# A change to a kernel

A Trainium2 kernel in raw Bass. Each change is traced through the code before it is run; then its result is given, and at the end why.

## The inputs

From the reference program:

~~~python
kernel_name = 'mk_gnn_ffn_d1_gnn_r32_80f084'
~~~

The reference program's inputs, by name, type and shape:

~~~text
x: float32 [3125, 256]
src: int32 [53125]
dst: int32 [53125]
edge_attr_16: float32 [53125, 16]
L0_gnn_ee_w1: float32 [5, 16, 256]
L0_gnn_ee_b1: float32 [5, 256]
L0_gnn_ee_w2: float32 [5, 256, 256]
L0_gnn_ee_b2: float32 [5, 256]
L0_gnn_eps: float32 [5]
L0_gnn_mlp_w1: float32 [5, 256, 512]
L0_gnn_mlp_b1: float32 [5, 512]
L0_gnn_bn1_g: float32 [5, 512]
L0_gnn_bn1_b: float32 [5, 512]
L0_gnn_mlp_w2: float32 [5, 512, 256]
L0_gnn_mlp_b2: float32 [5, 256]
L0_gnn_bn_g: float32 [5, 256]
L0_gnn_bn_b: float32 [5, 256]
L0_ffn_sW1: float32 [256, 256]
L0_ffn_sb1: float32 [256]
L0_ffn_sW2: float32 [256, 128]
L0_ffn_sb2: float32 [128]
L0_ffn_sW3: float32 [128, 256]
L0_ffn_sb3: float32 [256]
L0_ffn_eW1: float32 [4, 256, 128]
L0_ffn_eb1: float32 [4, 128]
L0_ffn_eW2: float32 [4, 128, 64]
L0_ffn_eb2: float32 [4, 64]
L0_ffn_eW3: float32 [4, 64, 256]
L0_ffn_eb3: float32 [4, 256]
L0_ffn_gW: float32 [256, 4]
L0_ffn_gb: float32 [4]
~~~

## The kernel

This version passes the check below. Parts that the changes do not touch are left out, as marked.

~~~python
import concourse.bass as bass
from concourse import mybir
from contextlib import ExitStack
F32 = mybir.dt.float32
F32R = mybir.dt.float32r
I32 = mybir.dt.int32
ALU = mybir.AluOpType
ACT = mybir.ActivationFunctionType
AX = mybir.AxisListType.X
ds = bass.ds
N, D, DE, L, E = 3125, 256, 16, 5, 53125
D2 = 2 * D
TP = 125
NT = N // TP
EC = E // TP
GS = 256
NG = (E + NT * (GS - 1)) // GS
UN = 8
NIT = NG // UN
assert NG % UN == 0 and N == NT * TP and E == EC * TP
RW = 2 + DE
SRC, DST, ATT = 0, 1, 2
EPS = 1e-5
BIG = 3.0e38
CH = [(t, min(4, NT - t)) for t in range(0, NT, 4)]
NCH = len(CH)
# ... lines 27 to 29 left out
TAIL = GS
Q = 4
BLK = 128 * Q
NBLK = -(-(E + TAIL) // (2 * BLK)) * 2
EP = NBLK * BLK
ATT_B = [(b, min(8, NBLK - b)) for b in range(0, NBLK, 8)]
FULL = E // BLK
FULL_P, REST = (E - FULL * BLK) // Q, E % Q
assert REST > 0
V_B1, V_G1, V_BB1, V_B2, V_G2, V_BB2, V_EPS, V_FLOOR, NV = 0, 4, 8, 12, 14, 16, 18, 19, 20
NE, EH1, EH2, SH1, SH2 = 4, 128, 64, 256, 128
class Link:
    def __init__(self, eng, sem, base=0):
        self.eng, self.sem, self.base, self.n = eng, sem, base, 0
# ... lines 44 to 47 left out
def gnn_moe_kernel(nc, x, src, dst, edge_attr, ee_w1, ee_b1, ee_w2, ee_b2, eps, mlp_w1, mlp_b1,
# ... lines 49 to 51 left out
    with ctx:
        def sb(name, shape, dt=F32):
            return ctx.enter_context(nc.sbuf_tensor(name, shape, dt))
        def sem(name):
            return ctx.enter_context(nc.semaphore(name))
        rec = nc.dram_tensor("edge_records", [E, RW], F32, kind="Internal").ap()
        ends_d = nc.dram_tensor("edge_ends", [E + TAIL, 2], F32, kind="Internal").ap()
        attr_t = nc.dram_tensor("attributes_t", [4 * DE, EP], F32, kind="Internal").ap()
        table = nc.dram_tensor("node_table", [N, D], F32, kind="Internal").ap()
        h = sb("h", [128, NT, D])
        agg = sb("agg", [128, NT, D])
# ... lines 63 to 66 left out
        node_tab = u_flat[:, 0:NT * D].rearrange("p (t d) -> p t d", d=D)
        yT = u_flat[:, 0:2 * N].rearrange("p (f n) -> p f n", f=2)
        ATT_W = NBLK * Q * DE
        att_all = u_flat[:, 0:ATT_W].rearrange("p (b q w) -> p b q w", q=Q, w=DE)
# ... lines 71 to 78 left out
        w1_high = sb("w1_high", [128, 1])
        w1_low = sb("w1_low", [128, 1])
        vec_all = sb("vec_all", [128, L, NV])
        vec = sb("vec", [128, NV])
# ... lines 83 to 98 left out
        first_edge = sb("first_edge", [1, NG], I32)
# ... lines 100 to 110 left out
        carve.at = 0
# ... lines 112 to 115 left out
        KA = 4 * DE + 2
        w1_raw = sb("w1_raw", [KA, D])
        w1_h = sb("w1_h", [KA, D], F32R)
        w1_l = sb("w1_l", [KA, D], F32R)
        w1_s = sb("w1_s", [KA, D], F32R)
        w2_raw = sb("w2_raw", [128, 2, D])
        w2_h = sb("w2_h", [128, 2, D], F32R)
        w2_l = sb("w2_l", [128, 2, D], F32R)
        b2_all = sb("b2_all", [128, D])
        m1 = sb("m1", [128, 2, D2])
        m2 = sb("m2", [128, 4, D])
        at = sb("at", [KA, UN, GS], F32R)
        meta = sb("meta", [128, UN, 2, 2], I32)
# ... lines 129 to 139 left out
        mv = sb("mv", [128, NT, 2])
        st_ln = sb("st_ln", [128, NT, 6])
        r_a, r_b, r_y, r_t, r_s, r_o = (sb(f"r{k}", [128, NT]) for k in range(6))
# ... lines 143 to 165 left out
        ps = ctx.enter_context(nc.psum_tensor("ps", [128, 8, 512], F32))
        edges_in, x_in, vec_in, moe_in = sem("edges_in"), sem("x_in"), sem("vec_in"), sem("moe_in")
        consts, pool_own = sem("consts"), sem("pool_own")
        zeros_made, parts_made, parts_summed = sem("zeros_made"), sem("parts_made"), sem("parts_summed")
        flag_made, groups_made, groups_summed = sem("flag_made"), sem("groups_made"), sem("groups_summed")
        ended_made, ended_summed = sem("ended_made"), sem("ended_summed")
# ... lines 172 to 184 stand in the diff
        at_in = [sem(f"at_in{b}") for b in range(UN)]
        meta_in = [sem(f"meta_in{b}") for b in range(UN)]
        gathered = [sem(f"gathered{b}") for b in range(4)]
        mm1, mm2, mm3 = sem("mm1"), sem("mm2"), sem("mm3")
        hid_high, hid_low, e_out = sem("hid_high"), sem("hid_low"), sem("e_out")
        msg_high, msg_low, picked, added = sem("msg_high"), sem("msg_low"), sem("picked"), sem("added")
        z_tr, z_ev0, z_ev1 = sem("z_tr"), sem("z_ev0"), sem("z_ev1")
        u_mm, u_ev, bn1_ready = sem("u_mm"), sem("u_ev"), sem("bn1_ready")
        v_made, z2_mm, z2_ev, bn2_ready = sem("v_made"), sem("z2_mm"), sem("z2_ev"), sem("bn2_ready")
        zn_made, zn_tr = sem("zn_made"), sem("zn_tr")
        xr_in, y_made, y_tr, y_ev0, y_ev1 = sem("xr_in"), sem("y_made"), sem("y_tr"), sem("y_ev0"), sem("y_ev1")
# ... lines 196 to 199 left out
        def rsqrt(link, dve, var, rows, n, asked):
            a, b, y, t = (r[0:rows, 0:n] for r in (r_a, r_b, r_y, r_t))
            link(nc.vector.tensor_scalar(a, var, EPS, None, ALU.add))
            nc.vector.reciprocal(b, a).then_inc(sqrt_ask, 1)
            dve.wait_ge(sqrt_done, asked)
            link(nc.vector.tensor_tensor(t, y, y, ALU.mult))
            link(nc.vector.tensor_tensor(t, t, a, ALU.mult))
            link(nc.vector.tensor_scalar(t, t, -0.5, 1.5, ALU.mult, ALU.add))
            link(nc.vector.tensor_tensor(y, y, t, ALU.mult))
            return y
# ... lines 210 to 216 stand in the diff
            dve.wait_ge(link.sem, link.base + link.n)
            for t in range(NT):
# ... lines 219 to 245 stand in the diff
            return att_all[:, b0:b0 + nb, :, :].rearrange("p b q w -> p (b q) w").unsqueeze(2)\
                .to_broadcast([128, nb * Q, 2, DE])
# ... lines 248 to 253 stand in the diff
                sp.dma_start(dst_i, dst.rearrange("(p c) -> p c", p=TP)).then_inc(edges_in, 16)
                sp.dma_start(dst_next[0:TP - 1, :], dst[EC:E].rearrange("(p c) -> p c", c=EC)[:, 0:1])\
                    .then_inc(edges_in, 16)
# ... lines 257 to 262 stand in the diff
                    def stage_att(k, b):
                        sp.dma_start(stage[0:TP, b, :, ATT:RW], att_p[:, ds(k * SB, SB), :])\
# ... lines 265 to 271 left out
                    sp.wait_ge(scattered[0], NSB // 2 * 16 * SB)
                    stage_att(NSB - 1, 0)
# ... lines 274 to 288 stand in the diff
                       (gW_s[:, :, :], gW.rearrange("(k p) e -> p k e", p=128)),
                       (gb_s[:, :], gb.unsqueeze(0).to_broadcast([128, NE])),
# ... lines 291 to 293 left out
                       (b_out[0:1, :], sb3.unsqueeze(0)),
                       (b_out[1:1 + NE, :], eb3)]
                for e in range(NE):
                    half = slice((e % 2) * EH2, (e % 2 + 1) * EH2)
                    moe += [(eW1_s[:, e, :, :], eW1[e, :, :].rearrange("(k p) f -> p k f", p=128)),
                            (eW2_s[:, e, half], eW2[e, :, :]),
                            (eW3_s[half, e // 2, :], eW3[e, :, :]),
# ... lines 301 to 307 stand in the diff
                sp.wait_ge(ends_out, 32)
            @block.gpsimd
            def _(pool):
                gp = nc.gpsimd
                gp.memset(lower[:, :], 1.0).then_inc(pool_own, 1)
                gp.memset(ones[:, :], 1.0).then_inc(pool_own, 1)
                gp.memset(ident[:, :], 0.0).then_inc(pool_own, 1)
                gp.memset(sel[:, :, :], 0.0).then_inc(pool_own, 1)
                pool.wait_ge(pool_own, 4)
                gp.affine_select(out=ident[:, :], in_=ident[:, :], compare_op=ALU.not_equal, fill=1.0,
                                 base=0, pattern=[[-1, 128]], channel_multiplier=1).then_inc(consts, 1)
                gp.affine_select(out=lower[:, :], in_=lower[:, :], compare_op=ALU.is_gt, fill=0.0,
                                 base=0, pattern=[[1, 128]], channel_multiplier=-1).then_inc(consts, 1)
                gp.affine_select(out=sel[:, :, :].rearrange("p q (r c) -> p q r c", r=2),
                                 in_=sel[:, :, :].rearrange("p q (r c) -> p q r c", r=2),
                                 compare_op=ALU.not_equal, fill=1.0, base=1,
                                 pattern=[[2, 2], [1, 2], [0, EH2]], channel_multiplier=-1).then_inc(consts, 1)
                gp.iota(iota_n[:, :], pattern=[[1, TP]], base=0, channel_multiplier=0,
                        allow_small_or_imprecise_dtypes=True).then_inc(consts, 1)
                gp.iota(part_id[:, :], pattern=[[0, 1]], base=0, channel_multiplier=1,
                        allow_small_or_imprecise_dtypes=True).then_inc(consts, 1)
                gp.iota(g_iota[:, :], pattern=[[1, NG]], base=0, channel_multiplier=0,
                        allow_small_or_imprecise_dtypes=True).then_inc(consts, 1)
                branch = is_unsorted(pool)
                with pool.If(branch):
                    def scatter(k, b, turn):
                        pool.wait_ge(staged, 3 * (k + 1))
                        pool.wait_ge(staged_att[b], 16 * turn)
                        pool.sem_inc(pool_pace)
                        for c in range(SB):
                            gp.indirect_dma_start(
                                rec, bass.IndirectOffsetOnAxis(ap=stage_ix[0:TP, b, c:c + 1], axis=0),
                                stage[0:TP, b, c, :], None).then_inc(scattered[b], 16)
                    with pool.Fori(0, NSB // 2) as i:
# ... lines 342 to 347 stand in the diff
                act.dma_start(ends_d[E:E + TAIL, :].unsqueeze(0), pad).then_inc(ends_out, 16)
                branch = is_unsorted(act)
                with act.If(branch):
                    act.wait_ge(places_made, 1)
                    def stage_block(k, b):
                        cols = ds(k * SB, SB)
                        o = stage[0:TP, b, :, :]
                        nc.scalar.copy(o[:, :, DST], dst_f[:, cols]).then_inc(staged, 1)
                        nc.scalar.copy(o[:, :, SRC].bitcast(I32), src_i[:, cols]).then_inc(staged, 1)
                        nc.scalar.copy(stage_ix[0:TP, b, :], place_i[:, cols]).then_inc(staged, 1)
# ... lines 358 to 364 left out
                    stage_block(NSB - 1, 0)
                with act.Else():
# ... lines 367 to 376 stand in the diff
                        nc.scalar.copy(hl_of(k, half)[..., 0:DE].bitcast(F32R), raw_of(k, half)).then_inc(att_high, 1)
                def evacuate(k):
                    b, (b0, nb) = k % 2, ATT_B[k]
# ... lines 380 to 396 left out
            def _(dve):
# ... lines 398 to 400 left out
                vc.memset(att_all[:, FULL:NBLK, :, :], 0.0).then_inc(zeros_made, 1)
                link(vc.memset(pad[:, :, SRC], 0.0))
                vc.memset(pad[:, :, DST], float(2 * N)).then_inc(zeros_made, 1)
                vc.memset(at[4 * DE:KA, :, :].bitcast(F32), 1.0).then_inc(d_pre, 1)
# ... lines 405 to 413 left out
                vc.tensor_reduce(breaks[0:TP, 0:1], bucket[:, 0:EC - 1], AX, ALU.add).then_inc(d_pre, 1)
# ... lines 415 to 426 left out
                vc.tensor_tensor(tile_part[0:TP, 1:NT], upto[0:TP, 1:NT], upto[0:TP, 0:NT - 1],
                                 ALU.subtract).then_inc(parts_made, 1)
# ... lines 429 to 456 left out
                with dve.If(branch):
# ... lines 458 to 465 left out
                    chain(vc.tensor_tensor(offset[0:TP, :], offset[0:TP, :], ps[0:TP, 2, 0:NT], ALU.add))
                    chain(vc.tensor_tensor(offset[0:TP, 1:NT], offset[0:TP, 1:NT], ps[0:TP, 6, 0:NT - 1], ALU.add))
                    for b in range(NT):
                        chain(vc.tensor_scalar(mask, bucket, float(b), None, ALU.is_equal))
                        chain(vc.tensor_tensor_scan(prefix, ones_c, mask, 0.0, ALU.mult, ALU.add))
                        chain(vc.tensor_scalar(prefix, prefix, offset[0:TP, b:b + 1], None, ALU.add))
# ... lines 472 to 483 stand in the diff
                        hl = hl_of(k, half)
                        vc.tensor_tensor(hl[..., DE:2 * DE], raw_of(k, half), hl[..., 0:DE], ALU.subtract)\
                            .then_inc(att_low, 1)
            @block.tensor
            def _(pe):
                pe.wait_ge(parts_made, 2)
                pe.wait_ge(consts, 6)
                nc.tensor.matmul(ps[0:NT, 0, 0:1], tile_part[0:TP, :], ones[0:TP, 0:1], start=True, stop=True)
                nc.tensor.matmul(ps[0:1, 1, 0:1], breaks[:, 0:1], ones[:, 0:1], start=True, stop=True)
                nc.tensor.matmul(ps[:, 2, 0:NT], lower[:, :], tile_part[:, :], start=True, stop=True)
                nc.tensor.matmul(ps[:, 6, 0:NT], ones[0:TP, :], upto[0:TP, :], start=True, stop=True)\
                    .then_inc(parts_summed, 1)
                pe.wait_ge(groups_made, 1)
                nc.tensor.matmul(ps[0:NT, 3, 0:1], lower[0:NT, 0:NT], groups[:, :], start=True, stop=True)\
                    .then_inc(groups_summed, 1)
                pe.wait_ge(ended_made, 1)
                nc.tensor.matmul(ps[:, 4, 0:NG], slack_b[:, :], ended[:, :], start=True, stop=True)
                nc.tensor.matmul(ps[:, 5, 0:NG], ones[0:NT, :], ended[:, :], start=True, stop=True)\
                    .then_inc(ended_summed, 1)
                for k, (b0, nb) in enumerate(ATT_B):
                    b = k % 2
                    pe.wait_ge(att_low, 2 * k + 2)
                    if k >= 2:
                        pe.wait_ge(att_ev, k - 1)
                    for r in range(nb // 2):
                        for q in range(Q):
                            last = nc.tensor.transpose(ps[:, 4 * b + r, q * 128:(q + 1) * 128],
                                                       att_hl[:, b, r * Q + q, :], ident[:, :])
                    last.then_inc(att_tr, 1)
        def groups_loop(eng, step):
            for b in range(UN):
                step(b, 0, b)
            with eng.Fori(1, NIT - 1) as i:
                for b in range(UN):
                    step(i * UN + b, i, b)
            for b in range(UN):
                step((NIT - 1) * UN + b, NIT - 1, b)
        def is_past(g, k):
# ... lines 522 to 567 stand in the diff
                        pool.wait_ge(e_out, l * NG + g + 1)
                        pool.sem_inc(pool_pace)
                        for j in range(2):
                            nc.gpsimd.indirect_dma_start(
                                e_sb[:, b % 4, j, :], None, table,
                                bass.IndirectOffsetOnAxis(ap=meta[:, b, j, SRC:SRC + 1], axis=0),
                                compute_op=ALU.add).then_inc(gathered[b % 4], 16)
# ... lines 575 to 580 stand in the diff
                for f in range(2):
                    act.wait_ge(z2_mm, l * NCH * 2 + c * 2 + f + 1)
                    nc.scalar.activation(z2[:, f, t0 * TP:t0 * TP + n], ps[:, (c % 2) * 2 + f, 0:n], ACT.Identity,
                                         bias=vec[:, V_B2 + f:V_B2 + f + 1]).then_inc(z2_ev, 1)
# ... lines 585 to 596 stand in the diff
                            act.wait_ge(mm2, l * NG + g - 1)
                        nc.scalar.activation(hid_h[:, b, :, :].rearrange("p a c -> p (a c)"), ps[:, b, :],
                                             ACT.Relu).then_inc(hid_high, 1)
                    def evacuate(g, i, b):
                        act.wait_ge(mm2, l * NG + g + 1)
                        if is_past(g, 4):
# ... lines 603 to 605 left out
                    def message_high(g, turn4, b):
# ... lines 607 to 609 left out
                        nc.scalar.activation(msg_h[:, b % 2, :, :], e_sb[:, b % 4, :, :], ACT.Relu)\
                            .then_inc(msg_high, 1)
# ... lines 612 to 614 left out
                    def step(g, i, b):
                        if has(g, 1):
                            hidden_high(g + 1, (b + 1) % 2)
                        if is_past(g, GATHER_LAG):
                            bb = (b - GATHER_LAG) % UN
                            back = 0 if b >= GATHER_LAG else 1
                            t4 = (turns4(g - GATHER_LAG) if isinstance(g, int)
                                  else l * (NG // 4) + (i - back) * 2 + bb // 4 + 1)
                            message_high(g - GATHER_LAG, t4, bb)
                        evacuate(g, i, b)
# ... lines 625 to 640 stand in the diff
                        n = nt * TP
                        if c >= 2:
                            act.wait_ge(z2_mm, l * NCH * 2 + (c - 1) * 2)
                        for f in range(4):
                            nc.scalar.activation(v[:, c % 2, f, 0:n], u[:, f, t0 * TP:t0 * TP + n], ACT.Relu,
# ... lines 646 to 656 left out
            def bn_affine(link, dve, n, v_g, v_b, asked, ready):
                y = rsqrt(link, dve, mv[:, 0:n, 1], 128, n, asked)
                link(nc.vector.tensor_tensor(r_s[:, 0:n], y, vec[:, v_g:v_g + n], ALU.mult))
                link(nc.vector.tensor_tensor(r_t[:, 0:n], mv[:, 0:n, 0], r_s[:, 0:n], ALU.mult))
                nc.vector.tensor_tensor(r_o[:, 0:n], vec[:, v_b:v_b + n], r_t[:, 0:n], ALU.subtract)\
                    .then_inc(ready, 1)
# ... lines 663 to 684 stand in the diff
                            out=hid_l[:, b, :, :].rearrange("p a c -> p (a c)"), in0=ps[:, b, :], scalar=0.0,
                            in1=hid_h[:, b, :, :].rearrange("p a c -> p (a c)").bitcast(F32), op0=ALU.max,
                            op1=ALU.subtract).then_inc(hid_low, 1)
                    def message_low(g, turn, b):
                        dve.wait_ge(meta_in[b], turn * 16)
# ... lines 690 to 695 left out
                        p.then_inc(picked, 1)
                        dve.wait_ge(msg_high, l * NG + g + 1)
                        vc.scalar_tensor_tensor(
# ... lines 699 to 701 left out
                            op1=ALU.subtract).then_inc(msg_low, 1)
                    def add_sums(g, b):
                        t = dve.value_load(group_tile[0:1, ds(g, 1)], min_val=0, max_val=NT - 1)
# ... lines 705 to 716 stand in the diff
                            message_low(g - GATHER_LAG, l * NIT + i - back + 1, bb)
                        if is_past(g, LAG_A):
                            add_sums(g - LAG_A, (b - LAG_A) % UN)
                    groups_loop(dve, step)
                    for k in range(NG - GATHER_LAG, NG + LAG_A - GATHER_LAG):
                        if k < NG:
# ... lines 723 to 734 stand in the diff
                    link(last)
                    dve.sem_inc(dve_pace)
                    for f in range(4):
# ... lines 738 to 743 stand in the diff
                            last = vc.bn_stats(st2[:, f, c, :], z2[:, f, t0 * TP:(t0 + nt) * TP])
                    link(last)
                    dve.sem_inc(dve_pace)
                    for f in range(2):
                        last = vc.bn_aggr(mv[:, f, :], st2[:, f, :, :].rearrange("p c s -> p (c s)"))
                    link(last)
                    bn_affine(link, dve, 2, V_G2, V_BB2, l * 2 + 3, bn2_ready)
                    for t in range(NT):
                        dve.wait_ge(zn_tr, l * NT + t + 1)
                        last = vc.scalar_tensor_tensor(out=h[0:TP, t, :], in0=ps[0:TP, t % 4, 0:D],
                                                       scalar=vec[0:TP, V_FLOOR:V_FLOOR + 1], in1=h[0:TP, t, :],
                                                       op0=ALU.max, op1=ALU.add)
                        last.then_inc(h_rows, 1)
                    dve.wait_ge(h_rows, (l + 2) * NT)
                    assert link.n == CL, link.n
            @block.tensor
            def _(pe):
                with pe.Fori(0, L) as l:
                    pe.wait_ge(w_ready, l + 1)
                    def hidden(g, turn, b):
                        pe.wait_ge(at_in[b], turn * 16)
                        if is_past(g, 2):
                            pe.wait_ge(hid_low, l * NG + g - 1)
                        for half in range(2):
                            last = nc.tensor.matmul(ps[:, b % 2, half * GS:(half + 1) * GS],
                                                    w1_s[:, half * 128:(half + 1) * 128], at[:, b, :],
                                                    start=True, stop=True)
                        last.then_inc(mm1, 1)
# ... lines 772 to 784 left out
                    def sums(g, b):
                        pe.wait_ge(picked, l * NG + g + 1)
# ... lines 787 to 795 left out
                    def step(g, i, b):
# ... lines 797 to 799 left out
                        if is_past(g, LAG):
                            sums(g - LAG, b)
                    groups_loop(pe, step)
                    for k in range(NG - LAG, NG):
# ... lines 804 to 822 stand in the diff
                            for k in range(2):
# ... lines 824 to 826 left out
                    for c, (t0, nt) in enumerate(CH):
                        n = nt * TP
                        pe.wait_ge(v_made, l * NCH * 4 + c * 4 + 4)
                        if c >= 2:
                            pe.wait_ge(z2_ev, l * NCH * 2 + (c - 1) * 2)
# ... lines 832 to 836 left out
                    for c, (t0, nt) in enumerate(CH):
                        pe.wait_ge(zn_made, l * NCH * 2 + c * 2 + 2)
                        for t in range(t0, t0 + nt):
                            if t >= 4:
                                pe.wait_ge(h_rows, (l + 1) * NT + t - 3)
# ... lines 842 to 844 left out
                            last.then_inc(zn_tr, 1)
# ... lines 846 to 851 stand in the diff
                    sp.dma_start(out.rearrange("(t p) d -> p t d", p=TP)[:, t0:t0 + nt, :],
                                 agg[0:TP, t0:t0 + nt, :]).then_inc(out_done, 16)
                sp.wait_ge(out_done, 16 * NCH)
# ... lines 855 to 862 left out
            def units(c):
                t0, nt = CH[c]
# ... lines 865 to 875 left out
            @block.vector
            def _(dve):
                vc = nc.vector
# ... lines 879 to 885 stand in the diff
                    vc.tensor_copy(yT[:, 1, t0 * TP:t0 * TP + n], ps[:, 2 * (c % 2) + 1, 0:n]).then_inc(y_ev1, 1)
                    dve.wait_ge(lg_mm, c + 1)
                    vc.tensor_tensor(lg[0:TP, t0:t0 + nt, :],
                                     ps[0:TP, 4 + c % 2, 0:nt * NE].rearrange("p (t e) -> p t e", e=NE),
                                     gb_s[0:TP, :].unsqueeze(1).to_broadcast([TP, nt, NE]), ALU.add)\
                        .then_inc(lg_ev, 1)
                dve.wait_ge(lg_ev, NCH)
# ... lines 893 to 897 left out
                vc.tensor_tensor(g_, g_, over(mx), ALU.subtract).then_inc(ex_ask, 1)
# ... lines 899 to 910 left out
                vc.tensor_tensor(g_, p_, over(mx), ALU.subtract).then_inc(ex_ask, 1)
# ... lines 912 to 917 left out
                vc.tensor_tensor(w5[0:TP, :, 1:1 + NE], p_, over(sm), ALU.mult).then_inc(w_made, 1)
                nd = 0
                for c, (t0, nt) in enumerate(CH):
# ... lines 921 to 924 left out
                    for q in range(2):
# ... lines 926 to 929 left out
                        vc.tensor_tensor(e2, e2, ps[:, 4 + (nd - 1) % 4, 0:n], ALU.mult).then_inc(d_ev, 1)
                    for t in range(t0, t0 + nt):
                        nd += 1
# ... lines 933 to 938 stand in the diff
                for c, (t0, nt) in enumerate(CH):
                    n = nt * TP
                    act.wait_ge(y_tr, c + 1)
                    nc.scalar.copy(yT[:, 0, t0 * TP:t0 * TP + n], ps[:, 2 * (c % 2), 0:n]).then_inc(y_ev0, 1)
                for k in range(2):
                    act.wait_ge(ex_ask, k + 1)
                    nc.scalar.activation(pr[0:TP, :, :], lg[0:TP, :, :], ACT.Exp).then_inc(ex_done, 1)
                na = 0
                for c, (t0, nt) in enumerate(CH):
                    if c >= 2:
                        act.wait_ge(out_made, CH[c - 1][0])
                    for _, bias, where in units(c):
                        na += 1
                        act.wait_ge(a_mm, na)
                        nc.scalar.activation(where, ps[:, (na - 1) % 4, 0:nt * TP], ACT.Relu, bias=bias)\
                            .then_inc(a_ev, 1)
            @block.tensor
            def _(pe):
                pe.wait_ge(y_made, NT)
# ... lines 958 to 1047 left out
~~~

## The check

Each version is built for the chip and then run in the instruction-level simulator with its race detector on. The run must end, and the outputs must be finite and agree with the reference within bounds. A version can fail by a data race, a semaphore race, a deadlock, NaN or inf, wrong values, a read of memory that it has not written, or a refusal by the build. The simulator fills memory that was never written with NaN and refuses most reads of bytes that still belong to an earlier tile. The race detector takes semaphore waits and drains, with what follows from them, as order. Queue order serves between TensorE's matmuls and transposes, except in the row-tile case below; on another engine it does not order a compute instruction's write after an earlier compute instruction's read, whatever the distance. It also counts as data races, when nothing orders them, two engines on one PSUM bank and 32-partition quadrant, reads included; two matmuls from different row tiles of one tiling mode into one bank and quadrant; and two Pool instructions in which different Q7 cores both read or both write the same 16 partitions, the cores being counted from each operand's start partition. A wait on an engine's compute instruction covers its earlier compute instructions. Most reads of SBUF or PSUM bytes last written under another tensor's name are refused, padding included.

## Change 1, to the kernel above

~~~diff
--- before.py
+++ after.py
@@ -172,13 +172,15 @@
         ends_made, ends_out, places_made = sem("ends_made"), sem("ends_out"), sem("places_made")
         pool_pace, dve_pace, sp_pace = sem("pool_pace"), sem("dve_pace"), sem("sp_pace")
         staged, d_rank = sem("staged"), sem("d_rank")
+        att_here, att_again = sem("att_here"), sem("att_again")
         staged_att = [sem(f"staged_att{b}") for b in range(2)]
         scattered = [sem(f"scattered{b}") for b in range(2)]
         d_pre, d_lay, d_moe = sem("d_pre"), sem("d_lay"), sem("d_moe")
         att_loaded = [sem(f"att_loaded{k}") for k in range(len(ATT_B))]
         att_high, att_low, att_tr, att_ev = sem("att_high"), sem("att_low"), sem("att_tr"), sem("att_ev")
         att_out = [sem(f"att_out{b}") for b in range(2)]
-        sqrt_ask, sqrt_done = sem("sqrt_ask"), sem("sqrt_done")
+        sqrt_ask, sqrt_done, norm_ready = sem("sqrt_ask"), sem("sqrt_done"), sem("norm_ready")
+        agg_set = sem("agg_set")
         h_rows, tab_made, tab_out = sem("h_rows"), sem("tab_made"), sem("tab_out")
         w_in, w_high, w_ready = sem("w_in"), sem("w_high"), sem("w_ready")
         m_in = sem("m_in")
@@ -210,7 +212,7 @@
         def sqrt_for(act, rows, n, asked):
             act.wait_ge(sqrt_ask, asked)
             nc.scalar.activation(r_y[0:rows, 0:n], r_b[0:rows, 0:n], ACT.Sqrt).then_inc(sqrt_done, 1)
-        def layer_norm(link, dve, a, o, asked, made):
+        def norm_stats(link, dve, a, asked, ready):
             for t in range(NT):
                 nc.vector.bn_stats(st_ln[0:TP, t, :], a[0:TP, t, :]).then_inc(link.sem, 1)
             link.n += NT
@@ -219,27 +221,37 @@
                 nc.vector.bn_aggr(mv[0:TP, t, :], st_ln[0:TP, t, :]).then_inc(link.sem, 1)
             link.n += NT
             dve.wait_ge(link.sem, link.base + link.n)
-            y = rsqrt(link, dve, mv[0:TP, :, 1], TP, NT, asked)
+            rsqrt(link, dve, mv[0:TP, :, 1], TP, NT, asked)
+            dve.sem_inc(ready)
+        def norm_apply(pool, a, o, nth, ready, made):
+            pool.wait_ge(ready, nth)
             for t in range(NT):
-                nc.vector.tensor_scalar(o[0:TP, t, :], a[0:TP, t, :], mv[0:TP, t, 0:1], y[0:TP, t:t + 1],
+                nc.gpsimd.tensor_scalar(o[0:TP, t, :], a[0:TP, t, :], mv[0:TP, t, 0:1], r_y[0:TP, t:t + 1],
                                         ALU.subtract, ALU.mult).then_inc(made, 1)
         ctx.enter_context(nc.allow_non_contiguous_dma(reason="small vectors and slot records"))
         def is_unsorted(eng):
             eng.wait_ge(flag_made, 1)
             return eng.value_load(unsorted[0:1, 0:1], min_val=0, max_val=E) > 0
-        def load_attributes(sp, a):
+        def load_attributes(sp, a, loaded):
             for k, (b0, nb) in enumerate(ATT_B):
-                for b in range(b0, min(b0 + nb, FULL)):
-                    sp.dma_start(att_all[:, b, :, :], a[b * BLK:(b + 1) * BLK, :]
-                                 .rearrange("(p q) w -> p q w", q=Q)).then_inc(att_loaded[k], 16)
+                whole = min(b0 + nb, FULL)
+                if a is edge_attr:
+                    sp.dma_start(att_all[:, b0:whole, :, :].rearrange("p b q w -> p b (q w)"),
+                                 a[b0 * BLK:whole * BLK, :].rearrange("(b p q) w -> p b (q w)", p=128, q=Q))\
+                        .then_inc(loaded(k), 16)
+                else:
+                    for b in range(b0, whole):
+                        sp.dma_start(att_all[:, b, :, :], a[b * BLK:(b + 1) * BLK, :]
+                                     .rearrange("(p q) w -> p q w", q=Q)).then_inc(loaded(k), 16)
                 if b0 <= FULL < b0 + nb:
                     sp.dma_start(att_all[0:FULL_P, FULL, :, :], a[FULL * BLK:FULL * BLK + FULL_P * Q, :]
-                                 .rearrange("(p q) w -> p q w", q=Q)).then_inc(att_loaded[k], 16)
+                                 .rearrange("(p q) w -> p q w", q=Q)).then_inc(loaded(k), 16)
                     sp.dma_start(att_all[FULL_P:FULL_P + 1, FULL, 0:REST, :], a[E - REST:E, :].unsqueeze(0))\
-                        .then_inc(att_loaded[k], 16)
+                        .then_inc(loaded(k), 16)
+                    break
         def loads_of(k):
             b0, nb = ATT_B[k]
-            return max(min(b0 + nb, FULL) - b0, 0) + (2 if b0 <= FULL < b0 + nb else 0)
+            return (1 if b0 < FULL else 0) + (2 if b0 <= FULL < b0 + nb else 0)
         def raw_of(k, half):
             b0, nb = ATT_B[k]
             b0, nb = b0 + half * nb // 2, nb // 2
@@ -248,6 +260,30 @@
         def hl_of(k, half):
             return att_hl[:, k % 2, 0:ATT_B[k][1] // 2 * Q, half * 4 * DE:(half + 1) * 4 * DE]\
                 .rearrange("p k (a w) -> p k a w", a=2)
+        VEC_IN = 16 * (4 * 3 + 2 * 3 + 1)
+        def load_edge_weights(sp, l):
+            for k in range(4):
+                sp.dma_start(w1_raw[k * DE:(k + 1) * DE, :],
+                             ee_w1[ds(l, 1), :, :].rearrange("a k d -> (a k) d")).then_inc(w_in, 16)
+            for k in range(2):
+                sp.dma_start(w1_raw[4 * DE + k:4 * DE + k + 1, :], ee_b1[ds(l, 1), :]).then_inc(w_in, 16)
+            sp.dma_start(w2_raw[:, :, :], ee_w2[ds(l, 1), :, :].rearrange("a (k p) d -> p (a k) d", p=128))\
+                .then_inc(w_in, 16)
+            sp.dma_start(b2_all[:, :], ee_b2[ds(l, 1), :].to_broadcast([128, D])).then_inc(w_in, 16)
+        W_LOADS = 8
+        def edge_weights_high(act, l):
+            act.wait_ge(w_in, (l + 1) * 16 * W_LOADS)
+            nc.scalar.copy(w1_h[:, :], w1_raw[:, :]).then_inc(w_high, 1)
+            nc.scalar.copy(w2_h[:, :, :], w2_raw[:, :, :]).then_inc(w_high, 1)
+        def edge_weights_low(link, dve, l):
+            vc = nc.vector
+            dve.wait_ge(w_high, (l + 1) * 2)
+            link(vc.tensor_tensor(w1_l[:, :], w1_raw[:, :], w1_h[:, :].bitcast(F32), ALU.subtract))
+            link(vc.tensor_scalar(w1_raw[:, :], w1_h[:, :].bitcast(F32), w1_high[0:KA, :], None, ALU.mult))
+            link(vc.scalar_tensor_tensor(out=w1_s[:, :], in0=w1_l[:, :].bitcast(F32), scalar=w1_low[0:KA, :],
+                                         in1=w1_raw[:, :], op0=ALU.mult, op1=ALU.add))
+            vc.tensor_tensor(w2_l[:, :, :], w2_raw[:, :, :], w2_h[:, :, :].bitcast(F32),
+                             ALU.subtract).then_inc(w_ready, 1)
         with nc.Block() as block:
             @block.sync
             def _(sp):
@@ -257,6 +293,14 @@
                 sp.dma_start(src_i, src.rearrange("(p c) -> p c", p=TP)).then_inc(edges_in, 16)
                 sp.dma_start(h[0:TP, :, :], x.rearrange("(t p) d -> p t d", p=TP)).then_inc(x_in, 16)
                 sp.wait_ge(zeros_made, 3)
+                load_attributes(sp, edge_attr, lambda k: att_loaded[k])
+                load_edge_weights(sp, 0)
+                for col, k, a in ((V_B1, 4, mlp_b1), (V_G1, 4, bn1_g), (V_BB1, 4, bn1_b),
+                                  (V_B2, 2, mlp_b2), (V_G2, 2, bn_g), (V_BB2, 2, bn_b)):
+                    for f in range(k):
+                        sp.dma_start(vec_all[:, :, col + f],
+                                     a[:, f * 128:(f + 1) * 128].rearrange("l p -> p l")).then_inc(vec_in, 16)
+                sp.dma_start(vec_all[:, :, V_EPS], eps.unsqueeze(0).to_broadcast([128, L])).then_inc(vec_in, 16)
                 branch = is_unsorted(sp)
                 with sp.If(branch):
                     att_p = edge_attr.rearrange("(p c) w -> p c w", p=TP)
@@ -274,15 +318,13 @@
                     sp.wait_ge(scattered[0], 16 * SB * ((NSB + 1) // 2))
                     sp.wait_ge(scattered[1], 16 * SB * (NSB // 2))
                     sp.dma_start(ends_d[0:E, :], rec[:, 0:ATT]).then_inc(ends_out, 16)
-                    load_attributes(sp, rec[:, ATT:RW])
-                with sp.Else():
-                    load_attributes(sp, edge_attr)
-                for l in range(L):
-                    for col, k, a in ((V_B1, 4, mlp_b1), (V_G1, 4, bn1_g), (V_BB1, 4, bn1_b),
-                                      (V_B2, 2, mlp_b2), (V_G2, 2, bn_g), (V_BB2, 2, bn_b)):
-                        sp.dma_start(vec_all[:, l, col:col + k],
-                                     a[l, :].rearrange("(f p) -> p f", p=128)).then_inc(vec_in, 16)
-                sp.dma_start(vec_all[:, :, V_EPS], eps.unsqueeze(0).to_broadcast([128, L])).then_inc(vec_in, 16)
+                    for k in range(len(ATT_B)):
+                        sp.wait_ge(att_loaded[k], 16 * loads_of(k))
+                    load_attributes(sp, rec[:, ATT:RW], lambda k: att_again)
+                    sp.wait_ge(att_again, 16 * (FULL + 2))
+                for k in range(len(ATT_B)):
+                    sp.wait_ge(att_loaded[k], 16 * loads_of(k))
+                    sp.sem_inc(att_here)
                 moe = [(sW1_s[:, :, :], sW1.rearrange("(k p) f -> p k f", p=128)),
                        (sW2_s[:, :, :], sW2.rearrange("(k p) f -> p k f", p=128)),
                        (sW3_s[:, :], sW3),
@@ -301,7 +343,7 @@
                             (eb2_s[half, e // 2:e // 2 + 1], eb2[e, :].unsqueeze(1))]
                 for o, i in moe:
                     sp.dma_start(o, i).then_inc(moe_in, 16)
-                sp.wait_ge(vec_in, 16 * (6 * L + 1))
+                sp.wait_ge(vec_in, VEC_IN)
                 sp.wait_ge(moe_in, 16 * len(moe))
                 for b in range(2):
                     sp.wait_ge(att_out[b], 32 * ((len(ATT_B) + 1 - b) // 2))
@@ -342,6 +384,7 @@
                         scatter(2 * i, 0, i + 1)
                         scatter(2 * i + 1, 1, i + 1)
                     scatter(NSB - 1, 0, NSB // 2 + 1)
+                norm_apply(pool, h, h, 1, norm_ready, h_rows)
             @block.scalar
             def _(act):
                 act.wait_ge(zeros_made, 3)
@@ -367,10 +410,11 @@
                     act.wait_ge(ends_made, 2)
                     act.dma_start(ends_d[0:E, :].rearrange("(p c) w -> p c w", p=TP), ends[0:TP, :, :])\
                         .then_inc(ends_out, 16)
+                edge_weights_high(act, 0)
                 sqrt_for(act, TP, NT, 1)
                 def high_part(k):
                     b0, nb = ATT_B[k]
-                    act.wait_ge(att_loaded[k], 16 * loads_of(k))
+                    act.wait_ge(att_here, k + 1)
                     if k >= 2:
                         act.wait_ge(att_tr, k - 1)
                     for half in range(2):
@@ -472,12 +516,13 @@
                         chain(vc.tensor_tensor(part, mask, prefix, ALU.mult))
                         chain(vc.tensor_tensor(rank, rank, part, ALU.add))
                     vc.tensor_copy(place_i, rank).then_inc(places_made, 1)
-                dve.wait_ge(vec_in, 16 * (6 * L + 1))
+                dve.wait_ge(vec_in, VEC_IN)
                 link(vc.tensor_scalar(vec_all[:, :, V_EPS], vec_all[:, :, V_EPS], 1.0, None, ALU.add))
                 link(vc.memset(vec_all[:, :, V_FLOOR], 0.0))
                 link(vc.memset(vec_all[:, L - 1:L, V_FLOOR], -BIG))
+                edge_weights_low(link, dve, 0)
                 dve.wait_ge(x_in, 16)
-                layer_norm(link, dve, h, h, 1, h_rows)
+                norm_stats(link, dve, h, 1, norm_ready)
                 for k, (b0, nb) in enumerate(ATT_B):
                     for half in range(2):
                         dve.wait_ge(att_high, 2 * k + half + 1)
@@ -522,46 +567,57 @@
             return not isinstance(g, int) or g >= k
         def has(g, k):
             return not isinstance(g, int) or g + k < NG
+        def make_table(engine, t0, nt):
+            engine.tensor_tensor(node_tab[0:TP, t0:t0 + nt, :], h[0:TP, t0:t0 + nt, :],
+                                 b2_all[0:TP, :].unsqueeze(1).to_broadcast([TP, nt, D]), ALU.add)\
+                .then_inc(tab_made, 1)
         LAG, LAG_A = 4, 5
         GATHER_LAG = 3
         with nc.Block() as block:
             @block.sync
             def _(sp):
+                def load_slots(g, b):
+                    first = sp.value_load(first_edge[0:1, ds(g, 1)], min_val=0, max_val=E)
+                    sp.dma_start(at[0:4 * DE, b, :].bitcast(F32), attr_t[:, ds(first, GS)]).then_inc(at_in[b], 16)
+                    sp.dma_start(meta[:, b, :, :].bitcast(F32), ends_d[ds(first, GS), :]
+                                 .rearrange("(j p) w -> p j w", j=2)).then_inc(meta_in[b], 16)
+                def store_table(chunks_before):
+                    for c, (t0, nt) in enumerate(CH):
+                        sp.wait_ge(tab_made, chunks_before + c + 1)
+                        sp.dma_start(table.rearrange("(t p) d -> p t d", p=TP)[:, t0:t0 + nt, :],
+                                     node_tab[0:TP, t0:t0 + nt, :]).then_inc(tab_out, 16)
+                for b in range(UN):
+                    load_slots(b, b)
+                store_table(0)
                 with sp.Fori(0, L) as l:
-                    sp.wait_ge(h_rows, (l + 1) * NT)
-                    for k in range(4):
-                        sp.dma_start(w1_raw[k * DE:(k + 1) * DE, :],
-                                     ee_w1[ds(l, 1), :, :].rearrange("a k d -> (a k) d")).then_inc(w_in, 16)
-                    for k in range(2):
-                        sp.dma_start(w1_raw[4 * DE + k:4 * DE + k + 1, :], ee_b1[ds(l, 1), :]).then_inc(w_in, 16)
-                    sp.dma_start(w2_raw[:, :, :], ee_w2[ds(l, 1), :, :].rearrange("a (k p) d -> p (a k) d", p=128))\
-                        .then_inc(w_in, 16)
-                    sp.dma_start(b2_all[:, :], ee_b2[ds(l, 1), :].to_broadcast([128, D])).then_inc(w_in, 16)
-                    def load_group(g, b):
-                        if is_past(g, UN):
-                            sp.wait_ge(mm1, l * NG + g - (UN - 1))
-                            sp.wait_ge(picked, l * NG + g - (UN - 1))
-                            sp.wait_ge(msg_high, l * NG + g - (UN - 1))
-                            sp.sem_inc(sp_pace)
-                        first = sp.value_load(first_edge[0:1, ds(g, 1)], min_val=0, max_val=E)
-                        sp.dma_start(at[0:4 * DE, b, :].bitcast(F32), attr_t[:, ds(first, GS)]).then_inc(at_in[b], 16)
-                        sp.dma_start(meta[:, b, :, :].bitcast(F32), ends_d[ds(first, GS), :]
-                                     .rearrange("(j p) w -> p j w", j=2)).then_inc(meta_in[b], 16)
-                    for b in range(UN):
-                        load_group(b, b)
                     for k in range(2):
                         sp.dma_start(m1[:, k, :], mlp_w1[ds(l, 1), k * 128:(k + 1) * 128, :]
                                      .rearrange("a p f -> (a p) f")).then_inc(m_in, 16)
                     for k in range(4):
                         sp.dma_start(m2[:, k, :], mlp_w2[ds(l, 1), k * 128:(k + 1) * 128, :]
                                      .rearrange("a p f -> (a p) f")).then_inc(m_in, 16)
+                    sp.wait_ge(w_ready, l + 1)
+                    sp.sem_inc(sp_pace)
+                    load_edge_weights(sp, (l + 1) % L)
                     with sp.Fori(1, NIT) as i:
                         for b in range(UN):
-                            load_group(i * UN + b, b)
+                            g = i * UN + b
+                            sp.wait_ge(mm1, l * NG + g - (UN - 1))
+                            sp.wait_ge(picked, l * NG + g - (UN - 1))
+                            sp.wait_ge(msg_high, l * NG + g - (UN - 1))
+                            sp.sem_inc(sp_pace)
+                            load_slots(g, b)
+                    sp.wait_ge(mm1, (l + 1) * NG)
+                    sp.wait_ge(picked, (l + 1) * NG)
+                    sp.wait_ge(msg_high, (l + 1) * NG)
+                    sp.sem_inc(sp_pace)
+                    for b in range(UN):
+                        load_slots(b, b)
+                    store_table((l + 1) * NCH)
             @block.gpsimd
             def _(pool):
                 with pool.Fori(0, L) as l:
-                    pool.wait_ge(tab_out, (l + 1) * 16)
+                    pool.wait_ge(tab_out, (l + 1) * 16 * NCH)
                     pool.sem_inc(pool_pace)
                     def gather(g, i, b):
                         pool.wait_ge(meta_in[b], (l * NIT + i + 1) * 16)
@@ -575,6 +631,10 @@
                     with pool.Fori(0, NIT) as i:
                         for b in range(UN):
                             gather(i * UN + b, i, b)
+                    for c, (t0, nt) in enumerate(CH):
+                        pool.wait_ge(w_in, (l + 2) * 16 * W_LOADS)
+                        pool.wait_ge(h_rows, (l + 1) * NT + t0 + nt)
+                        make_table(nc.gpsimd, t0, nt)
             def z2_out(act, l, c):
                 t0, nt = CH[c]
                 n = nt * TP
@@ -585,12 +645,6 @@
             @block.scalar
             def _(act):
                 with act.Fori(0, L) as l:
-                    act.wait_ge(w_in, (l + 1) * 16 * 8)
-                    nc.scalar.copy(w1_h[:, :], w1_raw[:, :]).then_inc(w_high, 1)
-                    nc.scalar.copy(w2_h[:, :, :], w2_raw[:, :, :]).then_inc(w_high, 1)
-                    act.wait_ge(tab_made, l + 1)
-                    act.dma_start(table.rearrange("(t p) d -> p t d", p=TP), node_tab[0:TP, :, :])\
-                        .then_inc(tab_out, 16)
                     def hidden_high(g, b):
                         act.wait_ge(mm1, l * NG + g + 1)
                         if is_past(g, 2):
@@ -625,16 +679,22 @@
                     groups_loop(act, step)
                     for g in range(NG - GATHER_LAG, NG):
                         message_high(g, turns4(g), g % UN)
-                    for c, (t0, nt) in enumerate(CH):
-                        n = nt * TP
+                    def z_out(c):
+                        n = CH[c][1] * TP
                         act.wait_ge(z_tr, l * NCH + c + 1)
                         if c >= 2:
                             act.wait_ge(u_mm, l * NCH * 4 + (c - 1) * 4)
                         nc.scalar.copy(zT[:, c % 2, 0, 0:n], ps[:, 6, 0:n]).then_inc(z_ev0, 1)
+                    z_out(0)
+                    for c, (t0, nt) in enumerate(CH):
+                        n = nt * TP
+                        if c + 1 < NCH:
+                            z_out(c + 1)
                         for f in range(4):
                             act.wait_ge(u_mm, l * NCH * 4 + c * 4 + f + 1)
                             nc.scalar.activation(u[:, f, t0 * TP:t0 * TP + n], ps[:, f, 0:n], ACT.Identity,
                                                  bias=vec[:, V_B1 + f:V_B1 + f + 1]).then_inc(u_ev, 1)
+                    edge_weights_high(act, l + 1)
                     sqrt_for(act, 128, 4, l * 2 + 2)
                     act.wait_ge(bn1_ready, l + 1)
                     for c, (t0, nt) in enumerate(CH):
@@ -663,22 +723,12 @@
             @block.vector
             def _(dve):
                 vc = nc.vector
+                for t0, nt in CH:
+                    make_table(vc, t0, nt)
                 with dve.Fori(0, L) as l:
-                    CL = 1 + 14 + 4 + 4
+                    CL = 1 + 14 + 4 + 3
                     link = Link(dve, d_lay, l * CL)
                     link(vc.tensor_copy(vec[:, :], vec_all[:, ds(l, 1), :].rearrange("p a v -> p (a v)")))
-                    dve.wait_ge(w_in, (l + 1) * 16 * 8)
-                    vc.tensor_tensor(node_tab[0:TP, :, :], h[0:TP, :, :],
-                                     b2_all[0:TP, :].unsqueeze(1).to_broadcast([TP, NT, D]), ALU.add)\
-                        .then_inc(tab_made, 1)
-                    link(vc.tensor_scalar(agg[0:TP, :, :], h[0:TP, :, :], vec[0:TP, V_EPS:V_EPS + 1], None, ALU.mult))
-                    dve.wait_ge(w_high, (l + 1) * 2)
-                    link(vc.tensor_tensor(w1_l[:, :], w1_raw[:, :], w1_h[:, :].bitcast(F32), ALU.subtract))
-                    link(vc.tensor_scalar(w1_raw[:, :], w1_h[:, :].bitcast(F32), w1_high[0:KA, :], None, ALU.mult))
-                    link(vc.scalar_tensor_tensor(out=w1_s[:, :], in0=w1_l[:, :].bitcast(F32), scalar=w1_low[0:KA, :],
-                                                 in1=w1_raw[:, :], op0=ALU.mult, op1=ALU.add))
-                    vc.tensor_tensor(w2_l[:, :, :], w2_raw[:, :, :], w2_h[:, :, :].bitcast(F32),
-                                     ALU.subtract).then_inc(w_ready, 1)
                     def hidden_low(g, b):
                         dve.wait_ge(hid_high, l * NG + g + 1)
                         vc.scalar_tensor_tensor(
@@ -705,12 +755,18 @@
                         dve.wait_ge(mm3, l * NG + g + 1)
                         if is_past(g, 1):
                             dve.wait_ge(added, l * NG + g)
+                        else:
+                            dve.wait_ge(agg_set, (l + 1) * 3)
                         dst_tile = agg[0:TP, ds(t, 1), :].rearrange("p a d -> p (a d)")
                         vc.tensor_tensor(dst_tile, dst_tile, ps[0:TP, 4 + b % 2, 0:D], ALU.add).then_inc(added, 1)
                     hidden_low(0, 0)
                     def step(g, i, b):
                         if has(g, 1):
                             hidden_low(g + 1, (b + 1) % 2)
+                        if isinstance(g, int) and g < 3:
+                            third = slice(g * NT // 3, (g + 1) * NT // 3)
+                            vc.tensor_scalar(agg[0:TP, third, :], h[0:TP, third, :], vec[0:TP, V_EPS:V_EPS + 1],
+                                             None, ALU.mult).then_inc(agg_set, 1)
                         if is_past(g, GATHER_LAG):
                             bb = (b - GATHER_LAG) % UN
                             back = 0 if b >= GATHER_LAG else 1
@@ -723,12 +779,17 @@
                             message_low(k, l * NIT + NIT, k % UN)
                         k -= LAG_A - GATHER_LAG
                         add_sums(k, k % UN)
-                    for c, (t0, nt) in enumerate(CH):
-                        n = nt * TP
+                    def z_out(c):
+                        n = CH[c][1] * TP
                         dve.wait_ge(z_tr, l * NCH + c + 1)
                         if c >= 2:
                             dve.wait_ge(u_mm, l * NCH * 4 + (c - 1) * 4)
                         vc.tensor_copy(zT[:, c % 2, 1, 0:n], ps[:, 7, 0:n]).then_inc(z_ev1, 1)
+                    z_out(0)
+                    for c, (t0, nt) in enumerate(CH):
+                        n = nt * TP
+                        if c + 1 < NCH:
+                            z_out(c + 1)
                         for f in range(4):
                             dve.wait_ge(u_ev, l * NCH * 4 + c * 4 + f + 1)
                             last = vc.bn_stats(st1[:, f, c, :], u[:, f, t0 * TP:t0 * TP + n])
@@ -738,6 +799,7 @@
                         last = vc.bn_aggr(mv[:, f, :], st1[:, f, :, :].rearrange("p c s -> p (c s)"))
                     link(last)
                     bn_affine(link, dve, 4, V_G1, V_BB1, l * 2 + 2, bn1_ready)
+                    edge_weights_low(link, dve, l + 1)
                     for c, (t0, nt) in enumerate(CH):
                         for f in range(2):
                             dve.wait_ge(z2_ev, l * NCH * 2 + c * 2 + f + 1)
@@ -804,19 +866,21 @@
                         sums(k, k)
                     pe.wait_ge(added, (l + 1) * NG)
                     pe.wait_ge(m_in, (l + 1) * 16 * 6)
-                    for c, (t0, nt) in enumerate(CH):
-                        n = nt * TP
-                        if c >= 1:
-                            pe.wait_ge(z_ev0, l * NCH + c)
-                            pe.wait_ge(z_ev1, l * NCH + c)
+                    def z_transposed(c):
+                        t0, nt = CH[c]
                         for half in range(2):
                             for t in range(nt):
                                 last = nc.tensor.transpose(ps[:, 6 + half, t * TP:(t + 1) * TP],
                                                            agg[0:TP, t0 + t, half * 128:(half + 1) * 128],
                                                            ident[0:TP, 0:TP])
                         last.then_inc(z_tr, 1)
+                    z_transposed(0)
+                    for c, (t0, nt) in enumerate(CH):
+                        n = nt * TP
                         pe.wait_ge(z_ev0, l * NCH + c + 1)
                         pe.wait_ge(z_ev1, l * NCH + c + 1)
+                        if c + 1 < NCH:
+                            z_transposed(c + 1)
                         for f in range(4):
                             if c >= 1:
                                 pe.wait_ge(u_ev, l * NCH * 4 + (c - 1) * 4 + f + 1)
@@ -846,6 +910,11 @@
         with nc.Block() as block:
             @block.sync
             def _(sp):
+                for b in range(UN):
+                    sp.wait_ge(at_in[b], 16 * (L * NIT + 1))
+                    sp.wait_ge(meta_in[b], 16 * (L * NIT + 1))
+                sp.wait_ge(w_in, 16 * W_LOADS * (L + 1))
+                sp.wait_ge(tab_out, 16 * NCH * (L + 1))
                 sp.dma_start(node_tab[0:TP, :, :], x.rearrange("(t p) d -> p t d", p=TP)).then_inc(xr_in, 16)
                 for c, (t0, nt) in enumerate(CH):
                     sp.wait_ge(out_made, t0 + nt)
@@ -879,7 +948,7 @@
                 link = Link(dve, d_moe)
                 dve.wait_ge(xr_in, 16)
                 link(vc.tensor_tensor(h[0:TP, :, :], h[0:TP, :, :], node_tab[0:TP, :, :], ALU.add))
-                layer_norm(link, dve, h, agg, 2 * L + 2, y_made)
+                norm_stats(link, dve, h, 2 * L + 2, norm_ready)
                 for c, (t0, nt) in enumerate(CH):
                     n = nt * TP
                     dve.wait_ge(y_tr, c + 1)
@@ -933,6 +1002,9 @@
                         dve.wait_ge(d_mm, nd)
                         vc.tensor_tensor(agg[0:TP, t, :], ps[0:TP, 4 + (nd - 1) % 4, 0:D], h[0:TP, t, :],
                                          ALU.add).then_inc(out_made, 1)
+            @block.gpsimd
+            def _(pool):
+                norm_apply(pool, h, agg, 2, norm_ready, y_made)
             @block.scalar
             def _(act):
                 sqrt_for(act, TP, NT, 2 * L + 2)
~~~

### Trace

1. Hunks in order.
- Semaphores `att_here`, `att_again`, `norm_ready`, `agg_set` are added.
- `layer_norm` splits into DVE `norm_stats` and Pool `norm_apply` (touches `mv`, `r_y`, `h`, `agg`).
- `load_attributes` batches eight blocks per DMA. `loads_of` is recounted.
- Edge weight helpers touch `w1_raw`, `w2_raw`, `b2_all`, `w1_h/l/s`, `w2_h/l`.
- Attribute, weight and vector loads move ahead of the branch. `vec_in` now counts to `VEC_IN`.
- Block 1 Pool runs `norm_apply`, and ACT and DVE make the layer 0 weights.
- Block 2: SP prefetches slots and weights and stores the table in 7 chunks. Pool builds `node_tab`. ACT, DVE and PE pipeline `z_out`/`z_transposed` over banks 6 and 7. `agg` is set in thirds, and `CL` changes.
- Block 3: SP drains the prefetches, and Pool applies the last norm.

2. Attribute counts. NBLK = 2*ceil(53381/1024) = 106, FULL = 103, FULL_P = 97, REST = 1. Chunk 0 issues one DMA for blocks 0..7. Both sides are [128, 8, 64], with source rows (b p q), which match the old per-block layout. Chunk 12 has b0 = 96 and whole = 103: one bulk DMA plus two rest DMAs, so `loads_of(12)` = 3, then `break`. Chunk 13 starts at 104, issues nothing, and `loads_of(13)` = 0. The unsorted reload issues 103 + 2 = 105, equal to `FULL + 2`.

3. Is the reload ordered with the first load, which writes the same bytes? `sp.wait_ge(att_loaded[k], 16 * loads_of(k))` for every k precedes it. ACT reads only after `att_here`, which follows `att_again`. The DVE zeros of blocks 103..105 precede both through `zeros_made` 3. Whether the staging scratch overlaps `att_all` rests on lines left out (100 to 115), so it is left unjudged.

4. Vector loads: 4*3 + 2*3 = 18, plus eps gives 19, which is `VEC_IN`/16. Destination `vec_all[:, :, col + f]` is [128, 5], and the source is [5,128] viewed as p l. The shapes agree.

5. Layer 0 weights. The DMAs number 4 + 2 + 1 + 1 = 8 = `W_LOADS`. ACT waits `w_in` 128, and DVE waits `w_high` 2. DVE overwrites `w1_raw` after the ACT copy that gave `w_high`. The line producing `w1_high` and `w1_low` is not printed, so its place before this use is not visible.

6. Pool norm. Operands are fp32 SBUF with [125,1] scalars `mv` and `r_y`. No PSUM is touched, so Pool may run it. `rsqrt` ends in a linked multiply, so `dve.sem_inc(ready)` comes after a wait for completion rather than after mere dispatch. All `bn_stats` reads of `h` were waited, and so was `x_in`. Each Pool instruction starts at partition 0, so each Q7 core keeps its own partitions.

7. Does block 2 DVE read `h` too early? `make_table(vc, t0, nt)` has no wait on `h_rows`. The writer is Pool in the previous `nc.Block`. Only the join between blocks orders it. The printed code already leans on that join: before the change, block 3 SP wrote `node_tab`, which shares `u_flat` with `u`, with no wait after the last ACT reads of `u`. That version passes under the detector, so the join orders finished engine work.

8. Table and `b2_all`. DVE makes 7 chunks, and `store_table(0)` waits `tab_made` 1..7 before SP enters layer 0 and loads over `b2_all`. In layer l, Pool waits `w_in` (l+2)*128 and `h_rows` (l+1)*25 + t0 + nt. For l = 0 that is 29 for the first chunk and 50 for the last. SP then waits `tab_made` up to 7(l+2) before the next overwrite. Pool's gather wait is 112(l+1): 112, 224, and so on up to 560 at l = 4. The final 672 is waited in block 3.

9. Does Pool write `node_tab` while `u` is still needed? `node_tab` covers `u_flat` 0..6399. An `h_rows` increment of layer l needs `zn_tr`, then `bn2_ready`, then all z2 statistics, hence all `v` made and all reads of `u`. This closes for `u`. If `z2` or the normalised tile lived in those bytes, later chunks would race. Their declarations are left out. The other direction is closed: ACT writes `u` only after all messages, whose gathers waited for every store.

10. Weight rotation. SP waits `w_ready` l+1 and then loads layer (l+1)%5. `w_ready` comes from the last DVE read of `w2_raw`. `edge_weights_high(act, l + 1)` overwrites `w1_h` and `w2_h` after the last `u_mm`, and PE had finished its edge matmuls before that. `w_high` becomes 2(l+2), and `w_ready` becomes l+2. The l = 4 round reloads layer 0 and nothing waits beyond it. `m1` and `m2` reload only after `store_table`, which follows every `zn_tr`, so PE is past them.

11. Slots. NG = 59500//256 = 232, NIT = 29. Each `at_in[b]` sees 1 + 5*29 = 146 loads, equal to `L * NIT + 1`. In the loop g = 8 waits `mm1` 1; the last, g = 231, waits l*232 + 224. The prefetch waits (l+1)*232 on `mm1`, `picked` and `msg_high`. Thus the old `at` and `meta` readers and the gathers are done. One load per slot semaphore is in flight.

12. Link count: 1 copy + 14 in two `bn_affine` + 4 `link(last)` + 3 weight links = 22 = `CL`. The assertion holds.

13. `agg` thirds are 0:8, 8:16, 16:25 at g = 0, 1, 2. The first `add_sums(0, ...)` is at g = 5 and waits `agg_set` 3(l+1). Later ones chain on `added`. The previous layer's PE reads of `agg` in `z_transposed` ended by its `z_tr`. DVE ends each layer on `h_rows` (l+2)*25, so `h` is complete.

14. PSUM pipeline. PE at c = 0 waits both evacuations of chunk 0, writes chunk 1 into banks 6 and 7, then runs u matmuls. ACT runs `z_out(1)` before evacuating u of chunk 0. At c = 3, `z_out(4)` waits `u_mm` for chunks 0..2, freeing `zT` slot 0. PE for chunk 2 needed `z_ev0` and `z_ev1` of chunk 2 and `u_ev` of chunk 1, already given. At c = 6 no further transpose is issued. No cycle forms, and bank 6 or 7 is never rewritten before its reader finishes.

15. Block 3. `norm_ready` reaches 2 and Pool waits 2. DVE overwrites `agg` only after `d_mm`, downstream of `y_made`. SP waits `tab_out` before replacing `node_tab`.

16. Weighing. No printed line yields a fault. The riskiest new access is Pool's `node_tab` write over `u_flat` during the tail of a layer, closed for `u` by `pool.wait_ge(h_rows, (l + 1) * NT + t0 + nt)`. Hidden overlays of `z2` or of staging scratch remain the main doubt, and would show as a data race. The forecast is a pass.

Verdict before the run: it passes the check (chance of passing: 77 in 100).

### Result

The version failed with a data race.

~~~text
PsumBankConflict: PSUM bank conflict (core 0): PE WRITE(ps) and the earlier DVE READ(ps) both use PSUM bank 0, partitions 0-31, and nothing orders them: the earlier instruction is DVE instruction #1423 and engine PE is only synchronized with DVE instructions through #1419.
Prior Instruction I-4474 : DVE TensorScalarPtr wait:S[zn_tr]>=R[DVE_tmp_4471] out=[dt.float32@h_set+6144:[[6400, 125], [1, 256]]] in=[dt.float32@ps_set:[[4096, 125], [1, 256]], dt.float32@vec_set+19:[[20, 125], [1, 1]], dt.float32@h_set+6144:[[6400, 125], [1, 256]]] op0=AluOpType.max reverse0=False op1=AluOpType.add reverse1=False apply_transpose=False is_tensor_scalar_addr=False is_scalar_tensor_tensor=True is_tensor_tensor_scan=False negate_second_output=False  update:S[h_rows]++1
Current Instruction I-4497 :  PE Matmult wait:S[at_in0]>=R[PE_tmp_4494] out=[dt.float32@ps_set:[[4096, 128], [1, 256]]] in=[dt.float32r@at_set:[[2048, 66], [1, 256]], dt.float32r@w1_s_set:[[256, 66], [1, 128]]] start_tensor_calc=True stop_tensor_calc=True tile_size=(128, 128) tile_position=(0, 0) 
~~~

## Trying a fix

The message sets PE's first `hidden` matmul of a layer, writing bank 0, against DVE #1423. Its `h_set+6144` is 24 * 256, so it is the read of `ps[0:TP, t % 4, 0:D]` for t = 24, also bank 0. PE's last wait, `h_rows` at (l + 1) * NT + 21, covers t = 20, DVE #1419. Formerly `w_ready` l + 1 came from DVE after its closing `h_rows` wait. The change moved it into the previous layer by `edge_weights_low(link, dve, l + 1)`, and `load_slots` refills `at` before `store_table`, so `at_in` gives no order either. PE must learn that all 25 reads ended. One wait on `h_rows` at PE's layer start also covers t = 21 to 23 in banks 1 to 3, and keeps both prefetches early.

~~~diff
--- before.py
+++ after.py
@@ -823,4 +823,5 @@
                 with pe.Fori(0, L) as l:
                     pe.wait_ge(w_ready, l + 1)
+                    pe.wait_ge(h_rows, (l + 1) * NT)
                     def hidden(g, turn, b):
                         pe.wait_ge(at_in[b], turn * 16)
~~~

`h_rows` is 25 from Pool before layer 0 and gains 25 from DVE per layer, so (l + 1) * NT is reached without PE's new matmuls: no deadlock. The next increments need `zn_tr` from PE and therefore follow this wait. No count or space changes. ACT and DVE first touch bank 0 through `mm1`. The remaining risk is a hidden overlay on `u_flat` or a race in a later layer, which layer 0 could not show. A pass is likely. Chance of passing: 85 in 100.

The patched version passed the check.

The run confirms that the wait on `h_rows` removes the conflict and that no other race appears in the simulator; the patched version was not run on a chip. The wait cures the fault. It gives up only PE's start on the next layer's edge matmuls before DVE has finished its last `h` rows; both prefetches stay early. The pairs in banks 1 to 3 were not run alone. An equal place would be just before the first `hidden`.

## Why change 1 failed

The rule that decides is the check's: two engines on one PSUM bank and 32-partition quadrant need an order, reads included. Before the change two paths gave it: the removed `sp.wait_ge(h_rows, (l + 1) * NT)` ahead of the slot loads, and the removed DVE layer head ahead of `w_ready`. A chip is exposed too: the matmul writes the very columns being read, and the Trainium skill's PSUM page says that such a meeting raises `PSUM_COLLISION` and spoils data.

The trace in hindsight. Step 14 asked only of banks 6 and 7 whether a bank is rewritten too early. Its "bank 6 or 7 is never rewritten" left the reuse of banks 0..3 across the layer edge unvisited. Step 10 noted that "`w_ready` becomes l+2" but took `w_ready` as a weights token only, though it also gated the next layer's PE. Step 11 took `mm1`, `picked` and `msg_high` as sufficient because the readers of `at` and `meta` were done. It never asked what the deleted wait of SP had given PE through `at_in`. Step 13 closed `h` by the DVE wait on (l+2)*25, which holds back DVE and not PE.

The printed tail wait `t - 3`, beside `ps[:, b % 2, ...]` in `hidden` and the new sources of `w_ready` and `at_in` in the diff, shows the gap. Step 6 also stated what `link` waits for, though its body is left out. Step 16's "No printed line yields a fault" was false. Its doubt went to hidden overlays, and its forecast of a pass was false; the patched version passed with those overlays untouched.

To carry over. When a prefetch or an early weight build removes a wait at a loop's edge, list every engine that was ordered through the semaphores behind it. For PE, compare the PSUM banks that other engines read or write last in one trip with the banks that PE writes first in the next.
